# A change to a kernel

A Trainium2 kernel in raw Bass. Each change is traced through the code before it is run; then its result is given, and at the end why.

## The inputs

From the reference program:

~~~python
kernel_name = 'mk_xattn_ffn_d1_seqx_r8_e0f634'
~~~

The reference program's inputs, by name, type and shape:

~~~text
x: float32 [128, 64, 128]
ctx_1024: float32 [128, 64, 128]
mask_BxS2_bf0: bool [128, 64]
L0_xattn_Wq: float32 [128, 1024]
L0_xattn_Wk: float32 [128, 1024]
L0_xattn_Wv: float32 [128, 1024]
L0_xattn_Wo: float32 [1024, 128]
L0_xattn_bo: float32 [128]
L0_ffn_w_gate: float32 [512, 128]
L0_ffn_w_up: float32 [512, 128]
L0_ffn_w_down: float32 [128, 512]
~~~

## The kernel

This version passes the check below.

~~~python
import math
from contextlib import ExitStack
import numpy as np
import concourse.bass as bass
from concourse import mybir
F32 = mybir.dt.float32
F32R = mybir.dt.float32r
BF16 = mybir.dt.bfloat16
U8 = mybir.dt.uint8
ALU = mybir.AluOpType
ACT = mybir.ActivationFunctionType
AX = mybir.AxisListType.X
P = 128
FLT_MAX = float(np.finfo(np.float32).max)
ROUND = 1.5 * 2.0**23
EPS_LN = 1e-5
EPS_Q = 1e-5
QMAX = 127.0
def build(nc, x, ctx, mask, wq, wk, wv, wo, bo, w_gate, w_up, w_down, ident, causal, chooser, out):
    B, S, D = x.shape
    INNER = wq.shape[1]
    DH = 64
    H = INNER // DH
    HP = H // 2
    F = w_gate.shape[0]
    FB = F // P
    PAIRS = B * S // P
    GP = 4
    GROUPS = PAIRS // GP
    BODY = 2 * GP
    BODIES = PAIRS // BODY
    BANK = 512
    SCALE = DH ** -0.5
    assert D == P and 2 * S == P and H == 16 and PAIRS % BODY == 0 and F == BANK
    tok = lambda a: a.rearrange("b s d -> (b s) d").rearrange("(g q p) d -> g p q d", q=GP, p=P)
    x_g, ctx_g, out_g = tok(x), tok(ctx), tok(out)
    with ExitStack() as es:
        sb = lambda name, shape, dt=F32: es.enter_context(nc.sbuf_tensor(name, shape, dt))
        sem = lambda name: es.enter_context(nc.semaphore(name))
        ps = lambda name, n: es.enter_context(nc.psum_tensor(name, [P, n * BANK], F32))
        ps_s = ps("ps_s", 2)
        ps_kv = ps("ps_kv", 2)
        ps_a = ps("ps_a", 1)
        ps_b = ps("ps_b", 1)
        ps_g = ps("ps_g", 1)
        ps_u = ps("ps_u", 1)
        ps_x = ps_u[:, 0:P]
        id_sb = sb("id_sb", [P, P])
        causal_sb = sb("causal_sb", [P, S])
        bo_sb = sb("bo_sb", [P, D])
        m_hi = sb("m_hi", [P, 2, HP, D], F32R)
        m_lo = sb("m_lo", [P, 2, HP, D], F32R)
        n_hi = sb("n_hi", [P, 2, HP, D], F32R)
        n_lo = sb("n_lo", [P, 2, HP, D], F32R)
        wg_t = sb("wg_t", [P, F], BF16)
        wu_t = sb("wu_t", [P, F], BF16)
        wd_t = sb("wd_t", [P, FB, D], BF16)
        ws = sb("ws", [P, 3])
        ws_rec = sb("ws_rec", [P, 3])
        ws_half = sb("ws_half", [P, 1])
        neg_half = sb("neg_half", [P, 1])
        neg_round = sb("neg_round", [P, 1])
        bias_sb = sb("bias_sb", [P, PAIRS, S])
        ctx_in = [sb(f"ctx_in{i}", [P, GP, D]) for i in range(2)]
        x_in = [sb(f"x_in{i}", [P, GP, D]) for i in range(2)]
        x_res = [sb(f"x_res{i}", [P, GP, D]) for i in range(2)]
        xn = [sb(f"xn{i}", [P, GP, D]) for i in range(2)]
        xn_t = [sb(f"xn_t{i}", [P, GP * P]) for i in range(2)]
        ct_hi = [sb(f"ct_hi{i}", [P, GP * P], F32R) for i in range(2)]
        ct_lo = [sb(f"ct_lo{i}", [P, GP * P], F32R) for i in range(2)]
        kp = [sb(f"kp{i}", [P, H, GP * P]) for i in range(2)]
        x1 = [sb(f"x1_{i}", [P, GP, D]) for i in range(2)]
        vp = [sb(f"vp{i}", [P, 2, HP, D]) for i in range(2)]
        prob = [sb(f"prob{i}", [P, H, S]) for i in range(2)]
        prob_t = sb("prob_t", [P, HP, P])
        row_max = [sb(f"row_max{i}", [P, H]) for i in range(2)]
        row_sum = sb("row_sum", [P, H])
        row_rec = [sb(f"row_rec{i}", [P, H]) for i in range(2)]
        st1, mv1, ve1, rs1 = sb("st1", [P, 6]), sb("mv1", [P, 2]), sb("ve1", [P, 1]), sb("rs1", [P, 1])
        st2, mv2, ve2, rs2 = sb("st2", [P, 6]), sb("mv2", [P, 2]), sb("ve2", [P, 1]), sb("rs2", [P, 1])
        xn2 = sb("xn2", [P, D])
        xq = sb("xq", [P, D])
        xq_t = sb("xq_t", [P, P], BF16)
        amax2, clip2, qs2 = sb("amax2", [P, 1]), sb("clip2", [P, 1]), sb("qs2", [P, 1])
        g_half = sb("g_half", [P, 4])
        h_scale = sb("h_scale", [P, 4])
        o_scale = sb("o_scale", [P, 4])
        tanh_sb = sb("tanh_sb", [P, F])
        gated = sb("gated", [P, F])
        hid = sb("hid", [P, F])
        hid_q = sb("hid_q", [P, F])
        hid_b = sb("hid_b", [P, F], BF16)
        hid_t = sb("hid_t", [P, FB, P], BF16)
        amax3, clip3, rec3, qs3 = (sb(n, [P, 1]) for n in ("amax3", "clip3", "rec3", "qs3"))
        scratch = kp[1][:, :, :].rearrange("p a b -> p (a b)")
        cut = lambda i, n=1024: scratch[:, i * 1024:i * 1024 + n]
        w_raw = [cut(0), cut(1), cut(2)]
        w_t = [cut(3 + i).rearrange("p (a d) -> p a d", d=D) for i in range(3)]
        wo_sb = cut(6).rearrange("p (a d) -> p a d", d=D)
        f_raw = vp[1][:, :, :, :].rearrange("p b a e -> p (b a e)")[:, 0:3 * F].rearrange("p (w f) -> p w f", w=3)
        tern = [hid, hid_q, gated]
        ones_sb = xn2
        f_sum = row_sum
        spare = kp[0][0:2, :, :].rearrange("p a b -> p (a b)")
        mask_bf = spare[:, 2048:4096].bitcast(BF16)
        mask_u8 = spare[:, 4096:5120].bitcast(U8)
        choose_f = sb("choose_f", [2, P])
        choose = sb("choose", [2, P], BF16)
        wqkv_in = [sem(f"w{n}_in") for n in "kqv"]
        wo_in, ffn_in, id_in, mask_in, small_in, bo_in = (sem(n) for n in (
            "wo_in", "ffn_in", "id_in", "mask_in", "small_in", "bo_in"))
        ctx_loaded = [sem(f"ctx_loaded{i}") for i in range(2)]
        x_loaded = [sem(f"x_loaded{i}") for i in range(2)]
        xres_loaded = [sem(f"xres_loaded{i}") for i in range(2)]
        stored = [sem(f"stored{i}") for i in range(2)]
        const_set, absum_done, mean_ready, mean_done, tern_step = (sem(n) for n in (
            "const_set", "absum_done", "mean_ready", "mean_done", "tern_step"))
        wt_ready, wt_evac, tern_t, tern_evac = (sem(n) for n in (
            "wt_ready", "wt_evac", "tern_t", "tern_evac"))
        m_ready, m_hi_done, m_lo_done, n_ready, n_hi_done, n_lo_done = (sem(n) for n in (
            "m_ready", "m_hi_done", "m_lo_done", "n_ready", "n_hi_done", "n_lo_done"))
        mask_step, maskrow_ready, bias_done = sem("mask_step"), sem("maskrow_ready"), sem("bias_done")
        ctxt_ready, xnt_ready, k_ready, v_ready, scores_ready = (sem(n) for n in (
            "ctxt_ready", "xnt_ready", "k_ready", "v_ready", "scores_ready"))
        pt_ready, attn_ready, xqt_ready, gate_ready, up_ready, ht_moved, down_ready = (sem(n) for n in (
            "pt_ready", "attn_ready", "xqt_ready", "gate_ready", "up_ready", "ht_moved", "down_ready"))
        ctxt_evac, xnt_evac, k_evac, v_evac, pt_evac, xqt_evac, exp_done, tanh_done = (sem(n) for n in (
            "ctxt_evac", "xnt_evac", "k_evac", "v_evac", "pt_evac", "xqt_evac", "exp_done", "tanh_done"))
        ctlo_ready, biased, max_done, sum_step, ln1_step, xn_ready = (sem(n) for n in (
            "ctlo_ready", "biased", "max_done", "sum_step", "ln1_step", "xn_ready"))
        x1_done, ln2_step, xq_ready, h_step, hq_ready, hb_ready, x2_done = (sem(n) for n in (
            "x1_done", "ln2_step", "xq_ready", "h_step", "hq_ready", "hb_ready", "x2_done"))
        shifted, normed, rstd1_done, rstd2_done, xres_ready = (sem(n) for n in (
            "shifted", "normed", "rstd1_done", "rstd2_done", "xres_ready"))
        HEADS_BY_PARITY = [*range(0, H, 2), *range(1, H, 2)]
        LN1_STEPS, LN2_STEPS, H_STEPS = 3, 9, 7
        def live(it, c, back=0):
            return not isinstance(it, int) or 0 <= BODY * it + c - back < PAIRS
        def group_ahead(it, c, n):
            return not isinstance(it, int) or 2 * it + c // GP + n < GROUPS
        def first(it, c):
            return isinstance(it, int) and it == 0 and c == 0
        def v_bank(it, c, u):
            return (2, 0, 0, 2)[u] if group_ahead(it, c, 1) else (2, 0, 1, 3)[u]
        def slots(slot, tail):
            for it in range(BODIES):
                for c in range(BODY):
                    slot(it, c)
            for c in range(BODY, BODY + tail):
                slot(BODIES - 1, c)
        block = es.enter_context(nc.Block())
        @block.sync
        def _(sp):
            sp.dma_start(mask_u8.rearrange("b (p j) -> b p j", j=S),
                         mask.rearrange("(p b) j -> b p j", b=2)).then_inc(mask_in, 16)
            sp.dma_start(causal_sb[:], causal).then_inc(small_in, 16)
            sp.dma_start(choose_f[:], chooser).then_inc(small_in, 16)
            sp.dma_start(id_sb[:], ident).then_inc(id_in, 16)
            for w, src in enumerate((wk, wq, wv)):
                sp.dma_start(w_raw[w], src).then_inc(wqkv_in[w], 16)
            sp.dma_start(x_in[0][:], x_g[0]).then_inc(x_loaded[0], 16)
            sp.dma_start(ctx_in[0][:], ctx_g[0]).then_inc(ctx_loaded[0], 16)
            for w, t in enumerate((w_gate, w_up)):
                sp.dma_start(f_raw[:, w, :].rearrange("p (a d) -> p a d", d=D),
                             t.rearrange("(a p) d -> p a d", p=P)).then_inc(ffn_in, 16)
            sp.dma_start(f_raw[:, 2, :], w_down).then_inc(ffn_in, 16)
            sp.dma_start(wo_sb, wo.rearrange("(a p) e -> p a e", p=P)).then_inc(wo_in, 16)
            sp.dma_start(bo_sb[:], bo.rearrange("(o d) -> o d", o=1).broadcast_to([P, D])).then_inc(bo_in, 16)
            sp.dma_start(x_in[1][:], x_g[1]).then_inc(x_loaded[1], 16)
            sp.dma_start(ctx_in[1][:], ctx_g[1]).then_inc(ctx_loaded[1], 16)
            sp.dma_start(x_res[0][:], x_g[0]).then_inc(xres_loaded[0], 16)
            def load_inputs(g):
                par = g % 2
                sp.wait_ge(xn_ready, GP * (g - 2) + GP)
                sp.dma_start(x_in[par][:], x_g[g]).then_inc(x_loaded[par], 16)
                sp.wait_ge(ctxt_ready, g - 1)
                sp.dma_start(ctx_in[par][:], ctx_g[g]).then_inc(ctx_loaded[par], 16)
            def slot(it, c):
                s = BODY * it + c
                g, q, par = 2 * it + c // GP, c % GP, c // GP % 2
                if q == 3 and g > 0 and live(it, c):
                    sp.wait_ge(x2_done, GP * g)
                    sp.dma_start(out_g[g - 1], x1[1 - par][:]).then_inc(stored[1 - par], 16)
                if live(it, c, 3):
                    sp.wait_ge(hb_ready, s - 2)
                    if live(it, c, 4):
                        sp.wait_ge(down_ready, s - 3)
                    sp.dma_start_transpose(hid_t[:, :, :], hid_b[:, :]).then_inc(ht_moved, 16)
                if q == 1 and live(it, c) and group_ahead(it, c, 1):
                    if g:
                        sp.wait_ge(x1_done, GP * g)
                    sp.dma_start(x_res[1 - par][:], x_g[g + 1]).then_inc(xres_loaded[1 - par], 16)
                if q == 2 and live(it, c) and group_ahead(it, c, 3):
                    load_inputs(g + 3)
            load_inputs(2)
            slots(slot, 3)
            sp.wait_ge(x2_done, PAIRS - 1)
            sp.dma_start(out_g[GROUPS - 1][:, 0:GP - 1, :], x1[1][:, 0:GP - 1, :]).then_inc(stored[1], 16)
            sp.wait_ge(x2_done, PAIRS)
            sp.dma_start(out_g[GROUPS - 1][:, GP - 1, :], x1[1][:, GP - 1, :]).then_inc(stored[1], 16)
            sp.wait_ge(stored[0], 16 * BODIES)
            sp.wait_ge(stored[1], 16 * (BODIES + 1))
        @block.tensor
        def _(pe):
            mm = nc.tensor.matmul
            banks = [ps_s[:, 0:BANK], ps_s[:, BANK:], ps_kv[:, 0:BANK], ps_kv[:, BANK:],
                     ps_a[:, :], ps_b[:, :], ps_g[:, :], ps_u[:, :]]
            pe.wait_ge(mask_step, 2)
            for k in range(8):
                mm(banks[k], choose[:], mask_bf[:, k * BANK:(k + 1) * BANK],
                   start=True, stop=True).then_inc(maskrow_ready, 1)
            def transpose_ctx(par, dst):
                for k in range(GP):
                    t = nc.tensor.transpose(dst[:, k * P:(k + 1) * P], ctx_in[par][:, k, :], id_sb[:])
                t.then_inc(ctxt_ready, 1)
            def transpose_weights(w):
                pe.wait_ge(wqkv_in[w], 16)
                for half in range(2):
                    pe.wait_ge(bias_done, 2 * w + half + 1)
                    for k in range(4):
                        a = 4 * half + k
                        t = nc.tensor.transpose(banks[2 * w + half][:, k * P:(k + 1) * P],
                                                w_raw[w][:, a * P:(a + 1) * P], id_sb[:])
                    t.then_inc(wt_ready, 1)
            pe.wait_ge(id_in, 16)
            transpose_weights(0)
            transpose_weights(1)
            pe.wait_ge(ctx_loaded[0], 16)
            pe.wait_ge(bias_done, 7)
            transpose_ctx(0, ps_g)
            transpose_weights(2)
            pe.wait_ge(wt_evac, 4)
            for par in range(2):
                r = slice(DH * par, DH * par + DH)
                for half in range(2):
                    for k in range(4):
                        a = 4 * half + k
                        t = mm(banks[2 * par + half][:, k * P:(k + 1) * P], w_t[0][r, a, :], w_t[1][r, a, :],
                               start=True, stop=True)
                    t.then_inc(m_ready, 1)
            def transpose_x(par):
                for k in range(GP):
                    t = nc.tensor.transpose(ps_a[:, k * P:(k + 1) * P], xn[par][:, k, :], id_sb[:])
                t.then_inc(xnt_ready, 1)
            def k_unit(h, par, dst):
                hi, lo = m_hi[:, h % 2, h // 2, :], m_lo[:, h % 2, h // 2, :]
                mm(dst, hi, ct_hi[par][:], start=True, stop=False)
                mm(dst, hi, ct_lo[par][:], start=False, stop=False)
                mm(dst, lo, ct_hi[par][:], start=False, stop=True).then_inc(k_ready, 1)
            pe.wait_ge(ctlo_ready, 1)
            pe.wait_ge(bias_done, 8)
            for n, h in enumerate(HEADS_BY_PARITY):
                if n % 4 == 0:
                    pe.wait_ge(m_lo_done, n // 4 + 1)
                elif n == 3:
                    pe.wait_ge(m_lo_done, 2)
                if n == 4:
                    pe.wait_ge(wt_evac, 6)
                    pe.wait_ge(xn_ready, GP)
                    transpose_x(0)
                if n == 8:
                    pe.wait_ge(absum_done, 3)
                    pe.wait_ge(const_set, 3)
                    mm(ps_kv[:, 0:3], ones_sb[:], f_sum[:, 0:3], start=True, stop=True).then_inc(mean_ready, 1)
                if n == 12:
                    pe.wait_ge(ctx_loaded[1], 16)
                    transpose_ctx(1, ps_b)
                    pe.wait_ge(xn_ready, 2 * GP)
                    pe.wait_ge(xnt_evac, 1)
                    transpose_x(1)
                if n >= 4:
                    pe.wait_ge(k_evac, n - 3)
                k_unit(h, 0, banks[(6, 7, 0, 1)[n % 4]])
            def rest_of_setup():
                def transpose_ternary(w, dst):
                    pe.wait_ge(tern_step, 3 * w + 3)
                    for k in range(4):
                        t = nc.tensor.transpose(dst[:, k * P:(k + 1) * P], tern[w][:, k * P:(k + 1) * P], id_sb[:])
                    t.then_inc(tern_t, 1)
                pe.wait_ge(m_lo_done, 4)
                for w in range(2):
                    transpose_ternary(w, banks[2 + w])
                pe.wait_ge(wo_in, 16)
                pe.wait_ge(k_evac, H)
                for par in range(2):
                    r = slice(DH * par, DH * par + DH)
                    for half in range(2):
                        if par == 1:
                            pe.wait_ge(ctlo_ready, 2)
                            pe.wait_ge(xnt_evac, 2)
                        for k in range(4):
                            a = 4 * half + k
                            t = mm(banks[(6, 4)[par] + half][:, k * P:(k + 1) * P], w_t[2][r, a, :], wo_sb[r, a, :],
                                   start=True, stop=True)
                        t.then_inc(n_ready, 1)
                pe.wait_ge(tern_evac, 2)
                transpose_ternary(2, banks[3])
            def slot(it, c):
                s = BODY * it + c
                g, q, par = 2 * it + c // GP, c % GP, c // GP % 2
                def v_quarter(u):
                    v_dst = banks[v_bank(it, c, u)]
                    if live(it, c):
                        if first(it, c):
                            pe.wait_ge(n_lo_done, u + 1)
                        if u == 0 and live(it, c, 1):
                            pe.wait_ge(v_evac, 8 * s)
                        elif u == 1:
                            pe.wait_ge(biased, s + 1)
                        elif u and group_ahead(it, c, 1):
                            pe.wait_ge(v_evac, 8 * s + (4, 2)[u == 3])
                        h2, half = u // 2, u % 2
                        hi, lo = (w[:, h2, 4 * half:4 * half + 4, :].rearrange("p a e -> p (a e)") for w in (n_hi, n_lo))
                        cols = slice(q * P, q * P + P)
                        mm(v_dst, ct_hi[par][:, cols], hi, start=True, stop=False)
                        mm(v_dst, ct_hi[par][:, cols], lo, start=False, stop=False)
                        mm(v_dst, ct_lo[par][:, cols], hi, start=False, stop=True).then_inc(v_ready, 1)
                def k_quarter(u):
                    k_dst = banks[3] if u in (0, 3) else banks[1]
                    if live(it, c) and group_ahead(it, c, 1):
                        if first(it, c) and u == 0:
                            pe.wait_ge(tern_evac, 3)
                        if u != 1:
                            pe.wait_ge(k_evac, 16 + 4 * s + (0, None, 2, 1)[u])
                        k_unit(4 * q + u, 1 - par, k_dst)
                if live(it, c):
                    if q == 0:
                        pe.wait_ge(k_evac, 16 * g + 16)
                        pe.wait_ge(xnt_evac, g + 1)
                    if first(it, c):
                        pe.wait_ge(mean_done, 1)
                    if live(it, c, 1):
                        pe.wait_ge(v_evac, 8 * s - 2)
                        if not isinstance(it, int) or group_ahead(it, c - 1, 1):
                            pe.wait_ge(k_evac, 16 + 4 * s - 1)
                    for half in range(2):
                        for b in range(2):
                            cols = slice(q * P + b * S, q * P + b * S + S)
                            t = mm(ps_s[b * S:(b + 1) * S, half * BANK:(half + 1) * BANK], xn_t[par][:, cols],
                                   kp[par][:, half * 8:half * 8 + 8, cols], start=True, stop=True)
                    t.then_inc(scores_ready, 1)
                if first(it, c):
                    rest_of_setup()
                early = q == 0 and group_ahead(it, c, 1)
                if early:
                    v_quarter(0)
                if live(it, c, 2):
                    if live(it, c, 3):
                        pe.wait_ge(h_step, H_STEPS * (s - 3) + 2)
                    pe.wait_ge(xq_ready, s - 1)
                    nc.tensor.transpose(ps_x, xq[:], id_sb[:]).then_inc(xqt_ready, 1)
                if live(it, c) and q == 0 and group_ahead(it, c, 1):
                    pe.wait_ge(ctlo_ready, g + 2)
                    pe.wait_ge(xnt_evac, g + 2)
                def prob_transposes(half, dst):
                    for k in range(4):
                        a = 4 * half + k
                        t = nc.tensor.transpose(
                            dst[:, k * P:(k + 1) * P],
                            prob[(c - 1) % 2][:, 2 * a:2 * a + 2, :].rearrange("p h j -> p (h j)"), id_sb[:])
                    t.then_inc(pt_ready, 1)
                if live(it, c, 1):
                    pe.wait_ge(normed, 2 * s - 1)
                    if live(it, c, 2):
                        pe.wait_ge(x1_done, s - 1)
                    prob_transposes(0, ps_a)
                if live(it, c, 2):
                    pe.wait_ge(xqt_evac, s - 1)
                    mm(ps_g[:, :], xq_t[:], wg_t[:], start=True, stop=True).then_inc(gate_ready, 1)
                    mm(ps_u[:, :], xq_t[:], wu_t[:], start=True, stop=True).then_inc(up_ready, 1)
                if not early:
                    v_quarter(0)
                if live(it, c, 1):
                    pe.wait_ge(normed, 2 * s)
                    prob_transposes(1, ps_b)
                k_quarter(0)
                if live(it, c, 3):
                    pe.wait_ge(ht_moved, 16 * (s - 2))
                    if live(it, c, 1):
                        pe.wait_ge(pt_evac, 2 * s - 1)
                    for k in range(FB):
                        t = mm(ps_a[:, D:2 * D], hid_t[:, k, :], wd_t[:, k, :], start=(k == 0), stop=(k == FB - 1))
                    t.then_inc(down_ready, 1)
                v_quarter(1)
                k_quarter(1)
                if live(it, c, 1):
                    pe.wait_ge(pt_evac, 2 * s)
                    pe.wait_ge(v_evac, 8 * s)
                    if live(it, c, 3):
                        pe.wait_ge(x2_done, s - 2)
                    for a in range(HP):
                        for b in range(2):
                            t = mm(ps_a[b * S:(b + 1) * S, 0:D], prob_t[:, a, b * S:(b + 1) * S],
                                   vp[(c - 1) % 2][:, b, a, :], start=(a == 0), stop=(a == HP - 1))
                    t.then_inc(attn_ready, 1)
                v_quarter(2)
                k_quarter(2)
                k_quarter(3)
                v_quarter(3)
                if live(it, c) and q == GP - 1 and group_ahead(it, c, 2):
                    pe.wait_ge(ctx_loaded[par], 16 * (it + 2))
                    pe.wait_ge(xn_ready, GP * g + 3 * GP)
                    pe.wait_ge(x1_done, s)
                    transpose_ctx(par, ps_b)
                    transpose_x(par)
            slots(slot, 3)
        @block.scalar
        def _(act):
            copy = lambda dst, src, **kw: nc.scalar.activation(dst, src, ACT.Copy, **kw)
            banks = [ps_s[:, 0:BANK], ps_s[:, BANK:], ps_kv[:, 0:BANK], ps_kv[:, BANK:],
                     ps_a[:, :], ps_b[:, :], ps_g[:, :], ps_u[:, :]]
            flat = lambda t: t.rearrange("p a d -> p (a d)")
            def take_ctx(par, g, src=ps_b):
                act.wait_ge(ctxt_ready, g + 1)
                copy(ct_hi[par][:], src[:, :]).then_inc(ctxt_evac, 1)
            def take_weights(w):
                for half in range(2):
                    act.wait_ge(wt_ready, 2 * w + half + 1)
                    copy(flat(w_t[w][:, 4 * half:4 * half + 4, :]), banks[2 * w + half]).then_inc(wt_evac, 1)
            take_weights(0)
            take_weights(1)
            take_ctx(0, 0, ps_g)
            take_weights(2)
            for k in range(4):
                act.wait_ge(m_ready, k + 1)
                copy(flat(m_hi[:, k // 2, 4 * (k % 2):4 * (k % 2) + 4, :]), banks[k], scale=SCALE).then_inc(m_hi_done, 1)
            def take_x(par, g):
                act.wait_ge(xnt_ready, g + 1)
                copy(xn_t[par][:], ps_a[:, :]).then_inc(xnt_evac, 1)
            def take_k(par, h, n, bank):
                act.wait_ge(k_ready, n)
                copy(kp[par][:, h, :], banks[bank]).then_inc(k_evac, 1)
            for n, h in enumerate(HEADS_BY_PARITY):
                if n == 4:
                    take_x(0, 0)
                if n == 12:
                    take_ctx(1, 1)
                    take_x(1, 1)
                take_k(0, h, n + 1, (6, 7, 0, 1)[n % 4])
            def rest_of_setup():
                def take_ternary(w, dst):
                    act.wait_ge(tern_t, w + 1)
                    copy(dst, banks[(2, 3, 3)[w]]).then_inc(tern_evac, 1)
                take_ternary(0, wg_t[:, :])
                take_ternary(1, wu_t[:, :])
                for k in range(4):
                    act.wait_ge(n_ready, k + 1)
                    copy(flat(n_hi[:, k // 2, 4 * (k % 2):4 * (k % 2) + 4, :]),
                         banks[(6, 7, 4, 5)[k]]).then_inc(n_hi_done, 1)
                exponential(0, 0)
                take_ternary(2, flat(wd_t[:, :, :]))
            def exponential(s, c):
                act.wait_ge(shifted, s + 1)
                nc.scalar.activation(prob[c % 2][:], prob[c % 2][:], ACT.Exp).then_inc(exp_done, 1)
            def slot(it, c):
                s = BODY * it + c
                g, q, par = 2 * it + c // GP, c % GP, c // GP % 2
                def take_v(u):
                    if live(it, c):
                        h2, half = u // 2, u % 2
                        act.wait_ge(v_ready, 4 * s + u + 1)
                        for b in range(2):
                            copy(flat(vp[c % 2][h2 * S:(h2 + 1) * S, b, 4 * half:4 * half + 4, :]),
                                 banks[v_bank(it, c, u)][b * S:(b + 1) * S, :]).then_inc(v_evac, 1)
                def take_k_quarter(u):
                    if live(it, c) and group_ahead(it, c, 1):
                        take_k(1 - par, 4 * q + u, 16 + 4 * s + u + 1, (3, 1, 1, 3)[u])
                def take_probs(half, src):
                    if live(it, c, 1):
                        act.wait_ge(pt_ready, 2 * s - 1 + half)
                        copy(flat(prob_t[:, 4 * half:4 * half + 4, :]), src[:, :]).then_inc(pt_evac, 1)
                if first(it, c):
                    rest_of_setup()
                if live(it, c, 2):
                    act.wait_ge(xqt_ready, s - 1)
                    copy(xq_t[:], ps_x, bias=-ROUND).then_inc(xqt_evac, 1)
                take_probs(0, ps_a)
                if live(it, c, 2):
                    act.wait_ge(gate_ready, s - 1)
                    act.wait_ge(ln2_step, LN2_STEPS * (s - 1))
                    nc.scalar.activation(tanh_sb[:], ps_g[:, :], ACT.Tanh,
                                         scale=g_half[:, (c - 2) % 4:(c - 2) % 4 + 1]).then_inc(tanh_done, 1)
                if group_ahead(it, c, 1):
                    take_v(0)
                    take_probs(1, ps_b)
                else:
                    take_probs(1, ps_b)
                    take_v(0)
                take_k_quarter(0)
                take_v(1)
                if live(it, c) and not first(it, c):
                    exponential(s, c)
                take_k_quarter(1)
                take_v(2)
                take_k_quarter(2)
                take_k_quarter(3)
                take_v(3)
                if live(it, c) and q == GP - 1 and group_ahead(it, c, 2):
                    take_ctx(par, g + 2)
                    take_x(par, g + 2)
            slots(slot, 3)
        @block.vector
        def _(dve):
            v = nc.vector
            v.memset(ones_sb[:], 1.0).then_inc(const_set, 1)
            v.memset(neg_half[:], -0.5).then_inc(const_set, 1)
            v.memset(neg_round[:], -ROUND).then_inc(const_set, 1)
            banks = [ps_s[:, 0:BANK], ps_s[:, BANK:], ps_kv[:, 0:BANK], ps_kv[:, BANK:],
                     ps_a[:, :], ps_b[:, :], ps_g[:, :], ps_u[:, :]]
            flat = lambda t: t.rearrange("p a d -> p (a d)")
            dve.wait_ge(mask_in, 16)
            v.tensor_copy(mask_bf, mask_u8).then_inc(mask_step, 1)
            dve.wait_ge(small_in, 32)
            v.tensor_copy(choose[:], choose_f[:]).then_inc(mask_step, 1)
            for k in range(8):
                dve.wait_ge(maskrow_ready, k + 1)
                n = BANK // S
                v.scalar_tensor_tensor(bias_sb[:, k * n:(k + 1) * n, :],
                                       banks[k].rearrange("p (n j) -> p n j", j=S), -FLT_MAX,
                                       causal_sb[:].rearrange("p (o j) -> p o j", o=1).broadcast_to([P, n, S]),
                                       ALU.mult, ALU.min).then_inc(bias_done, 1)
            def ln1_stats(par, q, t, first):
                if first is not None:
                    dve.wait_ge(x_loaded[par], first)
                v.bn_stats(st1[:], x_in[par][:, q, :]).then_inc(ln1_step, 1)
            def ln1_aggregate(t):
                v.bn_aggr(mv1[:], st1[:]).then_inc(ln1_step, 1)
                dve.wait_ge(ln1_step, LN1_STEPS * t + 2)
                v.tensor_scalar(ve1[:], mv1[:, 1:2], EPS_LN, None, ALU.add).then_inc(ln1_step, 1)
            def ln1_apply(par, q, t):
                dve.wait_ge(rstd1_done, t + 1)
                v.tensor_scalar(xn[par][:, q, :], x_in[par][:, q, :], mv1[:, 0:1], rs1[:],
                                ALU.subtract, ALU.mult).then_inc(xn_ready, 1)
            def split_ctx(par, g, src=ps_b):
                dve.wait_ge(ctxt_evac, g + 1)
                v.tensor_tensor(ct_lo[par][:], src[:, :], ct_hi[par][:].bitcast(F32), ALU.subtract).then_inc(ctlo_ready, 1)
            def low_part(dst, src, hi, factor, done):
                v.scalar_tensor_tensor(flat(dst), src, factor, flat(hi).bitcast(F32),
                                       ALU.mult, ALU.subtract).then_inc(done, 1)
            def m_low(k):
                dve.wait_ge(m_hi_done, k + 1)
                half = slice(4 * (k % 2), 4 * (k % 2) + 4)
                low_part(m_lo[:, k // 2, half, :], banks[k], m_hi[:, k // 2, half, :], SCALE, m_lo_done)
            def first_ln1(par, q, meanwhile=None):
                t = GP * par + q
                ln1_stats(par, q, t, 16 if q == 0 else None)
                dve.wait_ge(ln1_step, LN1_STEPS * t + 1)
                ln1_aggregate(t)
                if meanwhile is not None:
                    m_low(meanwhile)
                ln1_apply(par, q, t)
            for q in range(GP):
                if q == 2:
                    split_ctx(0, 0, ps_g)
                first_ln1(0, q, (None, None, 0, 1)[q])
            m_low(2)
            m_low(3)
            dve.wait_ge(ffn_in, 48)
            for w in range(3):
                v.tensor_reduce(f_sum[:, w:w + 1], f_raw[:, w, :], AX, ALU.add,
                                apply_absolute_value=True).then_inc(absum_done, 1)
            for q in range(GP):
                first_ln1(1, q)
            dve.wait_ge(mean_ready, 1)
            v.tensor_scalar(ws[:], ps_kv[:, 0:3], 1.0 / (F * D), EPS_Q, ALU.mult, ALU.max).then_inc(mean_done, 1)
            dve.wait_ge(mean_done, 1)
            v.reciprocal(ws_rec[:], ws[:]).then_inc(mean_done, 1)
            v.tensor_scalar(ws_half[:], ws[:, 0:1], 0.5, None, ALU.mult).then_inc(mean_done, 1)
            dve.wait_ge(mean_done, 3)
            for w in range(3):
                v.tensor_scalar(tern[w][:], f_raw[:, w, :], ws_rec[:, w:w + 1], ROUND,
                                ALU.mult, ALU.add).then_inc(tern_step, 1)
                dve.wait_ge(tern_step, 3 * w + 1)
                v.tensor_scalar(tern[w][:], tern[w][:], ROUND, 1.0, ALU.subtract, ALU.min).then_inc(tern_step, 1)
                dve.wait_ge(tern_step, 3 * w + 2)
                v.tensor_scalar(tern[w][:], tern[w][:], -1.0, None, ALU.max).then_inc(tern_step, 1)
            split_ctx(1, 1)
            def rest_of_setup():
                for k in range(4):
                    dve.wait_ge(n_hi_done, k + 1)
                    half = slice(4 * (k % 2), 4 * (k % 2) + 4)
                    low_part(n_lo[:, k // 2, half, :], banks[(6, 7, 4, 5)[k]], n_hi[:, k // 2, half, :], 1.0, n_lo_done)
            def slot(it, c):
                s = BODY * it + c
                g, q, par = 2 * it + c // GP, c % GP, c // GP % 2
                if live(it, c) and q == 0 and group_ahead(it, c, 1) and not first(it, c):
                    split_ctx(1 - par, g + 1)
                if live(it, c):
                    dve.wait_ge(scores_ready, s + 1)
                    pair_bias = bias_sb[:, s:s + 1, :] if isinstance(it, int) else bias_sb[:, bass.ds(s, 1), :]
                    v.tensor_tensor(prob[c % 2][:], ps_s[:, :].rearrange("p (h j) -> p h j", j=S),
                                    pair_bias.broadcast_to([P, H, S]), ALU.add).then_inc(biased, 1)
                    dve.wait_ge(biased, s + 1)
                    v.tensor_reduce(row_max[c % 2][:], prob[c % 2][:], AX, ALU.max).then_inc(max_done, 1)
                if first(it, c):
                    rest_of_setup()
                ffn, ahead = live(it, c, 2), live(it, c) and group_ahead(it, c, 2)
                kf, f = (c - 2) % 4, H_STEPS * (s - 2)
                if ahead:
                    ln1_stats(par, q, s + BODY, 16 * (it + 2) if q == 0 else None)
                    dve.wait_ge(ln1_step, LN1_STEPS * (s + BODY) + 1)
                if ffn:
                    dve.wait_ge(tanh_done, s - 1)
                    v.scalar_tensor_tensor(gated[:], tanh_sb[:], 1.0, ps_g[:, :], ALU.add, ALU.mult).then_inc(h_step, 1)
                if ahead:
                    ln1_aggregate(s + BODY)
                if live(it, c, 3):
                    dve.wait_ge(h_step, H_STEPS * (s - 2))
                    dve.wait_ge(down_ready, s - 2)
                    d = (c - 3) % BODY
                    o = x1[d // GP][:, d % GP, :]
                    v.scalar_tensor_tensor(o, ps_a[:, D:2 * D], o_scale[:, d % 4:d % 4 + 1], o,
                                           ALU.mult, ALU.add).then_inc(x2_done, 1)
                if ffn:
                    dve.wait_ge(h_step, f + 1)
                    dve.wait_ge(up_ready, s - 1)
                    v.tensor_tensor(hid[:], gated[:], ps_u[:, :], ALU.mult).then_inc(h_step, 1)
                if ffn:
                    dve.wait_ge(h_step, f + 2)
                    v.tensor_reduce(amax3[:], hid[:], AX, ALU.max, apply_absolute_value=True).then_inc(h_step, 1)
                    dve.wait_ge(h_step, f + 3)
                    v.tensor_scalar(clip3[:], amax3[:], h_scale[:, kf:kf + 1], EPS_Q, ALU.mult, ALU.max).then_inc(h_step, 1)
                    dve.wait_ge(h_step, f + 4)
                    v.reciprocal(rec3[:], clip3[:]).then_inc(h_step, 1)
                    dve.wait_ge(h_step, f + 5)
                    v.tensor_scalar(qs3[:], rec3[:], h_scale[:, kf:kf + 1], QMAX, ALU.mult, ALU.mult).then_inc(h_step, 1)
                if ahead:
                    ln1_apply(par, q, s + BODY)
                if ffn:
                    dve.wait_ge(h_step, f + 6)
                    if live(it, c, 3):
                        dve.wait_ge(hb_ready, s - 2)
                    v.tensor_scalar(hid_q[:], hid[:], qs3[:], ROUND, ALU.mult, ALU.add).then_inc(hq_ready, 1)
                if live(it, c, 1):
                    d = (c - 1) % BODY
                    kn, n = d % 4, LN2_STEPS * (s - 1)
                    x1_d = x1[d // GP][:, kn, :]
                    if kn == 0:
                        if isinstance(it, int):
                            gd = (s - 1) // GP
                            dve.wait_ge(xres_ready, gd + 1)
                            if gd >= 2:
                                dve.wait_ge(stored[gd % 2], 16 * (gd // 2))
                        else:
                            dve.wait_ge(xres_ready, 2 * it + d // GP + 1)
                            dve.wait_ge(stored[d // GP], 16 * it)
                    dve.wait_ge(attn_ready, s)
                    v.tensor_tensor(x1_d, ps_a[:, 0:D], x_res[d // GP][:, kn, :], ALU.add).then_inc(x1_done, 1)
                    dve.wait_ge(x1_done, s)
                    v.bn_stats(st2[:], x1_d).then_inc(ln2_step, 1)
                    dve.wait_ge(ln2_step, n + 1)
                if ffn:
                    v.tensor_scalar(o_scale[:, kf:kf + 1], clip3[:], ws[:, 2:3], 1.0 / QMAX,
                                    ALU.mult, ALU.mult).then_inc(h_step, 1)
                if live(it, c, 1):
                    v.bn_aggr(mv2[:], st2[:]).then_inc(ln2_step, 1)
                    dve.wait_ge(ln2_step, n + 2)
                    v.tensor_scalar(ve2[:], mv2[:, 1:2], EPS_LN, None, ALU.add).then_inc(ln2_step, 1)
                if live(it, c):
                    dve.wait_ge(exp_done, s + 1)
                    v.tensor_reduce(row_sum[:], prob[c % 2][:], AX, ALU.add).then_inc(sum_step, 1)
                    dve.wait_ge(sum_step, 2 * s + 1)
                    v.reciprocal(row_rec[c % 2][:], row_sum[:]).then_inc(sum_step, 1)
                if live(it, c, 1):
                    dve.wait_ge(rstd2_done, s)
                    v.tensor_scalar(xn2[:], x1_d, mv2[:, 0:1], rs2[:], ALU.subtract, ALU.mult).then_inc(ln2_step, 1)
                    dve.wait_ge(ln2_step, n + 4)
                    v.tensor_reduce(amax2[:], xn2[:], AX, ALU.max, apply_absolute_value=True).then_inc(ln2_step, 1)
                    dve.wait_ge(ln2_step, n + 5)
                    v.tensor_scalar(clip2[:], amax2[:], EPS_Q, 1.0 / QMAX, ALU.max, ALU.mult).then_inc(ln2_step, 1)
                    dve.wait_ge(ln2_step, n + 6)
                    v.reciprocal(qs2[:], clip2[:]).then_inc(ln2_step, 1)
                    v.tensor_scalar(g_half[:, kn:kn + 1], clip2[:], ws_half[:], None, ALU.mult).then_inc(ln2_step, 1)
                    dve.wait_ge(ln2_step, n + 7)
                    if ffn:
                        dve.wait_ge(xqt_ready, s - 1)
                    v.tensor_scalar(xq[:], xn2[:], qs2[:], ROUND, ALU.mult, ALU.add).then_inc(xq_ready, 1)
                    dve.wait_ge(ln2_step, n + 8)
                    v.tensor_scalar(h_scale[:, kn:kn + 1], g_half[:, kn:kn + 1], clip2[:], ws[:, 1:2],
                                    ALU.mult, ALU.mult).then_inc(ln2_step, 1)
            slots(slot, 3)
        @block.gpsimd
        def _(pool):
            p = nc.gpsimd
            def rstd(dst, src, done):
                p.tensor_tensor(dst[:], src[:], neg_half[:], ALU.pow).then_inc(done, 1)
            def residual(par, g, loaded):
                pool.wait_ge(xres_loaded[par], loaded)
                p.tensor_tensor(x_res[par][:], x_res[par][:],
                                bo_sb[:].rearrange("p (o d) -> p o d", o=1).broadcast_to([P, GP, D]),
                                ALU.add).then_inc(xres_ready, 1)
            pool.wait_ge(const_set, 3)
            for t in range(2 * GP):
                pool.wait_ge(ln1_step, LN1_STEPS * (t + 1))
                rstd(rs1, ve1, rstd1_done)
            pool.wait_ge(bo_in, 16)
            def slot(it, c):
                s = BODY * it + c
                q, par = c % GP, c // GP % 2
                rows = lambda t: t[:].rearrange("p (h o) -> p h o", o=1).broadcast_to([P, H, S])
                if live(it, c) and q == 0:
                    residual(par, 2 * it + par, 16 * (it + 1))
                if live(it, c):
                    pool.wait_ge(max_done, s + 1)
                    p.tensor_tensor(prob[c % 2][:], prob[c % 2][:], rows(row_max[c % 2]),
                                    ALU.subtract).then_inc(shifted, 1)
                if live(it, c) and group_ahead(it, c, 2):
                    pool.wait_ge(ln1_step, LN1_STEPS * (s + BODY + 1))
                    rstd(rs1, ve1, rstd1_done)
                if live(it, c, 2):
                    pool.wait_ge(hq_ready, s - 1)
                    if live(it, c, 3):
                        pool.wait_ge(ht_moved, 16 * (s - 2))
                    p.tensor_tensor(hid_b[:], hid_q[:], neg_round[:].broadcast_to([P, F]), ALU.add).then_inc(hb_ready, 1)
                if live(it, c, 1):
                    pool.wait_ge(ln2_step, LN2_STEPS * (s - 1) + 3)
                    rstd(rs2, ve2, rstd2_done)
                if live(it, c):
                    pool.wait_ge(sum_step, 2 * s + 2)
                    for half in range(2):
                        heads = slice(8 * half, 8 * half + 8)
                        p.tensor_tensor(prob[c % 2][:, heads, :], prob[c % 2][:, heads, :],
                                        rows(row_rec[c % 2])[:, heads, :], ALU.mult).then_inc(normed, 1)
            slots(slot, 3)
_INS = ["x", "ctx_1024", "mask_BxS2_bf0", "L0_xattn_Wq", "L0_xattn_Wk", "L0_xattn_Wv", "L0_xattn_Wo",
        "L0_xattn_bo", "L0_ffn_w_gate", "L0_ffn_w_up", "L0_ffn_w_down"]
def kernel(**inputs):
    import concourse.bacc as bacc
    from concourse.bass_utils import run_bass_kernel_spmd
    nc = bacc.Bacc("TRN2", target_bir_lowering=False, num_devices=1)
    arrays, args = {}, []
    for name in _INS:
        a = np.ascontiguousarray(inputs[name])
        arrays[f"in_{name}"] = a
    S = inputs["x"].shape[1]
    i, j = np.arange(P)[:, None] % S, np.arange(S)[None, :]
    arrays["c_ident"] = np.eye(P, dtype=np.float32)
    arrays["c_causal"] = np.where(j > i, -FLT_MAX, 0.0).astype(np.float32)
    arrays["c_chooser"] = (np.arange(P)[None, :] // S == np.arange(2)[:, None]).astype(np.float32)
    for name, a in arrays.items():
        args.append(nc.dram_tensor(name, a.shape, mybir.dt.from_np(a.dtype), kind="ExternalInput").ap())
    out = nc.dram_tensor("out", inputs["x"].shape, F32, kind="ExternalOutput").ap()
    build(nc, *args, out)
    r = run_bass_kernel_spmd(nc, [arrays], core_ids=[0])
    return r.results[0]["out"]
~~~

## The check

Each version is built for the chip and then run in the instruction-level simulator with its race detector on. The run must end, and the outputs must be finite and agree with the reference within bounds. A version can fail by a data race, a semaphore race, a deadlock, NaN or inf, wrong values, a read of memory that it has not written, or a refusal by the build. The simulator fills memory that was never written with NaN and refuses most reads of bytes that still belong to an earlier tile.

## Change 1, to the kernel above

~~~diff
--- before.py
+++ after.py
@@ -71,6 +71,7 @@
         kp = [sb(f"kp{i}", [P, H, GP * P]) for i in range(2)]
         x1 = [sb(f"x1_{i}", [P, GP, D]) for i in range(2)]
         vp = [sb(f"vp{i}", [P, 2, HP, D]) for i in range(2)]
+        v_rows = [sb(f"v_rows{i}", [P, HP, D]) for i in range(2)]
         prob = [sb(f"prob{i}", [P, H, S]) for i in range(2)]
         prob_t = sb("prob_t", [P, HP, P])
         row_max = [sb(f"row_max{i}", [P, H]) for i in range(2)]
@@ -113,6 +114,7 @@
         x_loaded = [sem(f"x_loaded{i}") for i in range(2)]
         xres_loaded = [sem(f"xres_loaded{i}") for i in range(2)]
         stored = [sem(f"stored{i}") for i in range(2)]
+        v_moved = [sem(f"v_moved{i}") for i in range(2)]
         const_set, absum_done, mean_ready, mean_done, tern_step = (sem(n) for n in (
             "const_set", "absum_done", "mean_ready", "mean_done", "tern_step"))
         wt_ready, wt_evac, tern_t, tern_evac = (sem(n) for n in (
@@ -186,6 +188,14 @@
                     if live(it, c, 4):
                         sp.wait_ge(down_ready, s - 3)
                     sp.dma_start_transpose(hid_t[:, :, :], hid_b[:, :]).then_inc(ht_moved, 16)
+                for h2 in range(2):
+                    if live(it, c):
+                        sp.wait_ge(v_evac, 4 * s + 2 * h2 + 2)
+                        if live(it, c, 2):
+                            sp.wait_ge(attn_ready, s - 1)
+                        for b in range(2):
+                            sp.dma_start(vp[c % 2][h2 * S:(h2 + 1) * S, b, :, :],
+                                         v_rows[h2][b * S:(b + 1) * S, :, :]).then_inc(v_moved[h2], 16)
                 if q == 1 and live(it, c) and group_ahead(it, c, 1):
                     if g:
                         sp.wait_ge(x1_done, GP * g)
@@ -304,11 +314,11 @@
                         if first(it, c):
                             pe.wait_ge(n_lo_done, u + 1)
                         if u == 0 and live(it, c, 1):
-                            pe.wait_ge(v_evac, 8 * s)
+                            pe.wait_ge(v_evac, 4 * s)
                         elif u == 1:
                             pe.wait_ge(biased, s + 1)
                         elif u and group_ahead(it, c, 1):
-                            pe.wait_ge(v_evac, 8 * s + (4, 2)[u == 3])
+                            pe.wait_ge(v_evac, 4 * s + (2, 1)[u == 3])
                         h2, half = u // 2, u % 2
                         hi, lo = (w[:, h2, 4 * half:4 * half + 4, :].rearrange("p a e -> p (a e)") for w in (n_hi, n_lo))
                         cols = slice(q * P, q * P + P)
@@ -330,7 +340,7 @@
                     if first(it, c):
                         pe.wait_ge(mean_done, 1)
                     if live(it, c, 1):
-                        pe.wait_ge(v_evac, 8 * s - 2)
+                        pe.wait_ge(v_evac, 4 * s - 1)
                         if not isinstance(it, int) or group_ahead(it, c - 1, 1):
                             pe.wait_ge(k_evac, 16 + 4 * s - 1)
                     for half in range(2):
@@ -385,7 +395,8 @@
                 k_quarter(1)
                 if live(it, c, 1):
                     pe.wait_ge(pt_evac, 2 * s)
-                    pe.wait_ge(v_evac, 8 * s)
+                    pe.wait_ge(v_moved[0], 32 * s)
+                    pe.wait_ge(v_moved[1], 32 * s)
                     if live(it, c, 3):
                         pe.wait_ge(x2_done, s - 2)
                     for a in range(HP):
@@ -459,9 +470,9 @@
                     if live(it, c):
                         h2, half = u // 2, u % 2
                         act.wait_ge(v_ready, 4 * s + u + 1)
-                        for b in range(2):
-                            copy(flat(vp[c % 2][h2 * S:(h2 + 1) * S, b, 4 * half:4 * half + 4, :]),
-                                 banks[v_bank(it, c, u)][b * S:(b + 1) * S, :]).then_inc(v_evac, 1)
+                        if live(it, c, 1):
+                            act.wait_ge(v_moved[h2], 32 * s)
+                        copy(flat(v_rows[h2][:, 4 * half:4 * half + 4, :]), banks[v_bank(it, c, u)]).then_inc(v_evac, 1)
                 def take_k_quarter(u):
                     if live(it, c) and group_ahead(it, c, 1):
                         take_k(1 - par, 4 * q + u, 16 + 4 * s + u + 1, (3, 1, 1, 3)[u])
~~~

### Trace

1. The diff by hunk.
 - It adds `v_rows`, two SBUF tensors `[P, HP, D]` in F32.
 - It adds semaphores `v_moved[0..1]`.
 - SP slot: after the transpose, four DMAs per pair from `v_rows[h2]` to `vp[c % 2]`. They wait on `v_evac` and `attn_ready` and increment `v_moved[h2]`.
 - PE `v_quarter`: thresholds on `v_evac` become `4 * s`, `4 * s + 2` and `4 * s + 1`.
 - PE before scores: `8 * s - 2` becomes `4 * s - 1`.
 - PE before attention: `v_evac` is replaced by both `v_moved` at `32 * s`.
 - ACT `take_v`: waits on `v_moved[h2]`, then one 128-partition copy of a bank into `v_rows[h2]`, with one increment.

2. Does it fit? `mask_bf` has 4096 columns, so PAIRS is 64. Main bytes per partition:
 - m and n tensors 32768, `bias_sb` 16384, ctx_in through ct_lo 28672, `kp` 65536, `vp` 16384.
 - prob and prob_t 12288, `x1` 4096, FFN rows 8192, bf16 weights 3072, hid_b and hid_t 2048, and id, causal, bo, xn2, xq, xq_t, choose about 3300.
 That is about 192.8 KB, plus roughly 1.5 KB of small tensors. `v_rows` adds 2 x 4096 = 8192, giving about 202.5 KB. The Trainium skill's SBUF page gives about 208 KiB usable (212992 bytes), so near 10 KB remains. Two more semaphores stay below the 256 on the core, of which some are reserved.

3. Does the layout survive? The old copy put bank rows `b*S..` into `vp[h2*S.., b, 4*half..]`. Now `v_rows[h2][b*S + j, 4*half + a, e]` holds bank row b*S + j. The DMA sends rows `b*S:(b+1)*S` to `vp[c % 2][h2*S:(h2+1)*S, b, :, :]`. For h2=1, b=0, rows 0..63 go to partitions 64..127 at b=0, as before. Shapes are [64, 8, 128] on both sides, F32 to F32, with no cast and partitions in dim 0. The mapping is equal.

4. Operand legality: the ACT copy reads `banks[...]` `[128, 512]` in PSUM and writes `flat` of `[128, 4, 128]` in SBUF. Both are 512 wide at partition 0. The DMAs touch SBUF only and are issued from SP.

5. Count of `v_evac`: four per pair. Slot s, u=0 writes bank 2, last used by quarter 3 of pair s-1, so it needs 4s. For u=2 (bank 0 again) quarter 1 must be out, which is 4s+2. For u=3 (bank 2) quarter 0 must be out, which is 4s+1. `(2, 1)[u == 3]` gives exactly these. The scores write banks 0 and 1, so pair s-1 quarters 0 to 2 must be out: 4(s-1)+3 = 4s-1. In the last group quarter 2 uses bank 1 (covered by the same 4s-1) and quarter 3 uses bank 3 (covered by 4s at the next u=0). On entry to that group `k_evac, 16 * g + 16` covers the K use of bank 3. No stale constant is left: the only other `v_evac` wait was the one before attention.

6. SP thresholds: h2=0 waits 4s+2, quarters 0 and 1 of pair s; h2=1 waits 4s+4. Each `v_rows[h2]` is fully written by then. At s=0 these are 2 and 4, so no byte is read unwritten. At s=63 they are 254 and 256, and 256 is the final count.

7. Can ACT overwrite `v_rows[h2]` while a DMA still reads it? At slot s, u=0 or 1 waits `v_moved[0]` at 32*s, and u=2 or 3 waits `v_moved[1]`. Each pair adds 2 x 16 = 32, so 32*s is complete landing for pairs 0..s-1. The copy is held until both reads finish.

8. Can a partial count satisfy these waits? Two DMAs in flight share one semaphore, which the skill's DMA page warns about for intermediate values. Here only the sum of both is awaited. Could pair s start adding before PE has passed 32*s? SP issues pair s after ACT's `v_evac` 4s+2 (or 4s+4), and ACT had seen 32*s before those copies. So the value is already at least 32*s from earlier pairs alone, and no mixture meets the wait early. At s=64 PE awaits 2048, with all 128 DMAs per semaphore issued. The pages used here state no semaphore value ceiling, so a small uncertainty remains.

9. WAR on `vp[c % 2]`: pair s reuses the buffer of pair s-2, whose attention runs in PE slot s-1 and makes `attn_ready` s-1. SP waits that value for s >= 2; for s=5 it waits 4, meaning pairs 0..3. The increment is on the last matmul, and matmuls complete in order. Closed.

10. RAW on `vp`: PE slot s reads `vp[(c - 1) % 2]` after both semaphores reach 32*s. For s=1 that is 32, pair 0 fully landed. In tail slot c=8 of the last body, (8-1)%2=1 is the buffer of pair 63. The Trainium skill says the full increment means landed data.

11. `vp[1]` also holds `f_raw`. The first DMA into it is pair 1, after `v_evac` 6. ACT reached that through `v_ready`, PE had passed `rest_of_setup` with `tern_step` 9, and DVE's third ternary read of `f_raw` precedes that. The f_raw loads themselves were awaited by `ffn_in` 48. The chain holds. `vp[0]` and `v_rows` alias nothing.

12. Deadlock: SP formerly ran ahead and now stalls in slot s until `take_v(3)`. Does slot s need anything SP issues later?
 - PE's down matmul waits `ht_moved` 16*(s-2), issued by SP in slot s before the moves; its `hb_ready` s-2 comes from Pool slot s-1 and `down_ready` s-3 from PE slot s-1.
 - `v_quarter(1)` follows the down matmul and needs only `biased` s+1.
 - Attention in slot s and all of ACT's `v_moved` waits at 32*s need SP slot s-1, whose last wait is `v_evac` 4s, supplied by ACT slot s-1.

13. Trips by hand. Slot 0: ACT waits no `v_moved`, copies four quarters; SP issues moves after 2 and 4. Slot 1: ACT waits 32 on each, PE attention waits 32; both come from slot 0. Slot 3: SP transpose waits `hb_ready` 1 from Pool slot 2, then moves. The cycle does not form.

14. Delayed loads: `x_res` for group g+1 goes out in SP slot 4g+1 and is needed in Pool slot 4g+4. `load_inputs(g + 3)` in slot 4g+2 waits `xn_ready` 4g+8 (DVE slot 4g-1) and `ctxt_ready` g+2 (end of slot 4g-1); its data is first needed in slot 4g+4. The store at slot 4g+3 waits `x2_done` 4g, reached in DVE slot 4g+2; the reuse of x1 it frees is at slot 4g+5. All lead by at least one slot. In the tail `live(it, c)` is false, so no move is issued and the final stores follow as before.

15. DMA transpose beside ordinary copies: transposes all issue from SP, one stream, and the skill says a transpose next to ordinary DMAs needs nothing. hid_b and hid_t keep their waits.

16. Weighing: no race, wrong count or cycle was found. The riskiest access is the DMA write into `vp[c % 2]` against attention of pair s-2, closed by `sp.wait_ge(attn_ready, s - 1)`; next is the ACT rewrite of `v_rows`, closed by `act.wait_ge(v_moved[h2], 32 * s)`. The forecast is a pass, with slight doubt over the semaphore value 2048.

Verdict before the run: it passes the check (chance of passing: 90 in 100).

### Result

The version passed the check.

## Why change 1 passed

A near version deadlocked:

~~~text
DeadlockException: Deadlock detected!
simulate(): machine quiescent with 6 timeline(s) still parked — deadlock:
  Core 0: PE waits for SP, SP waits for ACT, ACT waits for PE.
  Core 0: PE is stuck at I-1297 (EventSemaphore, just before kernel.py:392): ht_moved (Sem147) is 0 and must be >= 16. SP I-103 (DmaTransposeAnt, kernel.py:191) would add 16, but comes 3 instructions after I-99, where SP is stuck; 63 more instructions would add to it.
[cut]
~~~

From that version to this one:

~~~diff
--- before.py
+++ after.py
@@ -184,10 +184,10 @@
                     sp.wait_ge(x2_done, GP * g)
                     sp.dma_start(out_g[g - 1], x1[1 - par][:]).then_inc(stored[1 - par], 16)
+                if live(it, c, 3):
+                    sp.wait_ge(hb_ready, s - 2)
+                    if live(it, c, 4):
+                        sp.wait_ge(down_ready, s - 3)
+                    sp.dma_start_transpose(hid_t[:, :, :], hid_b[:, :]).then_inc(ht_moved, 16)
                 for h2 in range(2):
-                    if h2 == 1 and live(it, c, 3):
-                        sp.wait_ge(hb_ready, s - 2)
-                        if live(it, c, 4):
-                            sp.wait_ge(down_ready, s - 3)
-                        sp.dma_start_transpose(hid_t[:, :, :], hid_b[:, :]).then_inc(ht_moved, 16)
                     if live(it, c):
                         sp.wait_ge(v_evac, 4 * s + 2 * h2 + 2)
~~~

The easiest place to break is SP's position in slot 3. PE runs `pe.wait_ge(ht_moved, 16 * (s - 2))`, here 16, before `v_quarter(1)`. The new moves wait on `sp.wait_ge(v_evac, 4 * s + 2 * h2 + 2)`, which is 14 for `h2` 0 and needs quarter 1 of pair 3 evacuated. The passing version issues `sp.dma_start_transpose(hid_t[:, :, :], hid_b[:, :])` before the `h2` loop. Its own waits, `hb_ready` 1 here and `down_ready` `s - 3` later, come from slot s-1, so PE is released.

The near version put that transpose under `if h2 == 1`, behind the `h2` 0 wait. The message shows the ring: PE waits for `ht_moved` (0, needs 16), SP's I-103 would add 16 but follows I-99, where SP is stuck, SP waits for ACT, and ACT waits for PE. The message does not print I-99's wait; it is likely `v_evac` 14. The deciding rule comes from the code: SP runs its waits in program order, so a producer placed behind a wait that depends on its own consumer never issues.

The buffers hold through `act.wait_ge(v_moved[h2], 32 * s)`, `attn_ready` `s - 1`, and PE's two `v_moved` waits.

The trace in hindsight. The forecast was right, and step 12 decided it: it places the transpose before the moves and `v_quarter(1)` after the down matmul, which is the ring the near version closes.

One phrase in step 12 is false: SP slot s-1, "whose last wait is `v_evac` 4s". For s-1 of at least 2, `attn_ready` s-2 follows it before the `h2` 1 moves, and `x1_done` or the `load_inputs` waits can come later in the slot. PE makes `attn_ready` s-2 in slot s-2, so no cycle follows.

The space sum, thresholds, slot leads and final counts recount correctly. The pass settles, for the simulator, the doubt in steps 8 and 16 over the value 2048; the chip was not run.

To carry over. When an in-order DMA queue gains waits on a later stage's evacuation, check that every DMA which that stage's producer needs first is issued ahead of those waits, tracing the first slot where both are live.
